# A change to a kernel

A Trainium2 kernel in raw Bass. Each change is traced through the code before it is run; then its result is given, and at the end why.

## The inputs

The reference program's inputs, by name, type and shape:

~~~text
L0_attn_x: float32 [4, 1024, 128]
L0_attn_slope_rate: float32 [8, 1, 1]
L0_attn_qkvu_w: float32 [512, 128]
L0_attn_qkvu_b: float32 [512]
L0_attn_out_w: float32 [128, 128]
L0_attn_out_b: float32 [128]
L0_attn_theta: float32 [8, 1, 16]
L0_ffn_wqkv: float32 [2, 128, 1536]
L0_ffn_q_scale: float32 [2, 64]
L0_ffn_k_scale: float32 [2, 64]
L0_ffn_wo: float32 [2, 512, 128]
L0_ffn_ln_g: float32 [2, 128]
L0_ffn_ln_b: float32 [2, 128]
L0_ffn_w1: float32 [2, 128, 682]
L0_ffn_b1: float32 [2, 682]
L0_ffn_w2: float32 [2, 341, 128]
L0_ffn_b2: float32 [2, 128]
L1_attn_wave_w: float32 [16, 128]
L1_attn_wave_b: float32 [16]
L1_attn_kernel_w: float32 [512, 128]
L1_attn_kernel_b: float32 [512]
L1_attn_out_w: float32 [128, 128]
L1_ffn_gate_w: float32 [128, 8]
L1_ffn_gate_b: float32 [8]
L1_ffn_w1: float32 [8, 128, 128]
L1_ffn_b1: float32 [8, 128]
L1_ffn_w2: float32 [8, 128, 128]
L1_ffn_b2: float32 [8, 128]
L1_ffn_w3: float32 [8, 128, 128]
L1_ffn_b3: float32 [8, 128]
~~~

## The kernel

This version passes the check below. Parts that the changes do not touch are left out, as marked.

~~~python
import math
from contextlib import ExitStack
import concourse.bass as bass
from concourse import mybir
F32 = mybir.dt.float32
BF16 = mybir.dt.bfloat16
I32 = mybir.dt.int32
U32 = mybir.dt.uint32
ALU = mybir.AluOpType
ACT = mybir.ActivationFunctionType
AXX = mybir.AxisListType.X
P = 128
B, N, D = 4, 1024, 128
T = N // P
BLK = 512
J = N // BLK
TB = BLK // P
LN_EPS = 1e-5
H, HD = 8, 16
G = 2
RMS_EPS = 1e-6
TWO_PI_HI, TWO_PI_MID, TWO_PI_LO = 6.28125, 0.0019350051879882812, 3.0199159819e-07
PI_IN = 3.1415925
ROUND = 12582912.0
LAYERS, HB, DH, WIN = 2, 8, 64, 64
INNER = HB * DH
PAIRS = HB // 2
HID = int(D * 4 * 2 / 3)
FB = -(-HID // P)
FW = [min(P, HID - P * i) for i in range(FB)]
HALF = P // 2
MASKED = -1e30
S, KS = 33, 64
CW = 2 * H + H * S
SC = 3
NCH = S // SC
CHUNKS = T * NCH
BCH = TB * NCH
GB = 6
LAG = 2
HALF_TABLE = 2 * NCH - 1
E_ = 8
EARLY = B - 1
def ap3(tensor_ap, dims):
    return bass.AP(tensor=tensor_ap.tensor, offset=tensor_ap.offset, ap=[tensor_ap.ap[0]] + [list(d) for d in dims])
def plan(steps):
    where, nxt, turns = {}, {}, {}
    for part_, b, what, *a in steps:
        for key, pool in KEYS[part_][what](*a):
            i = nxt.get(pool, 0)
            bank = pool[i % len(pool)]
            nxt[pool] = i + 1
            where[(b, *key)] = (bank, turns.get(bank, 0))
            turns[bank] = turns.get(bank, 0) + 1
    return where, turns
PROJ, SCORE, TURN, CB = ("pa", "pb"), ("sc",), ("ta", "tb"), ("c0", "c1")
FIRST_AT = (0.0, 27.61, 55.22, 82.83)
SECOND_AT = (0.0, 27.61, 55.22, 82.83)
TAIL_AT = 21.94
SECOND_LAYER = 9.0
OPENING_AT = (-10.02, -8.96, -8.18, -7.82, -7.49, -7.26, -7.09, -6.96, -6.78, -6.42, -6.24, -6.23, -5.49, -4.17, -3.83, -3.72, -3.41, -3.27, -3.2, -2.79, -2.78, -2.77, -2.76, -2.75, -2.49, -2.42, -2.27, -2.26, -2.25, -2.24, -2.23, -2.22, -2.19, -2.18, -2.13, -0.83)
DENSE_AT = ((5.59, 5.61, 5.89, 6.03, 6.23, 6.61), (9.33, 9.57, 9.81, 9.82, 10.54, 10.77), (14.63, 14.84, 15.16, 15.84, 16.08, 16.75, 17.15, 17.74), (18.22, 18.4, 18.45, 19.2, 19.51, 19.63, 20.16, 20.81))
HEAD_AT = ((17.93, 17.99, 18.0, 18.13, 18.14, 18.21, 19.38), (21.23, 21.24, 22.92, 23.7, 24.34, 25.36))
CHUNK = (0, 8, 9, 30, 45, 60, 75, 88)
CHUNK_AT = (19.61, 21.76, 23.16, 28.75, 33.26, 37.56, 41.27, 45.64)
SUM_LAG = 0.42
AT = {
# ... lines 68 to 71 left out
NORMS = (0, 1, 2, 3, 4, 6, 5, 7)
def norm_steps(m):
    return [("mean", m), ("var", m)]
def feed_forward_steps(l, j):
    return norm_steps(2 + 2 * l + j) + [("ff", l, j, f) for f in range(FB)] + [("down", l, j)]
def opening_steps():
    steps = [("zero",), ("xT",)] + [("kq", i) for i in range(2 * J * G)] + [("vu",), ("kt",), ("u",), ("KV",), ("E", 0), ("E", 1), ("heads", 0), ("E", 2), ("heads", 1)]
    steps += [("square", 0), ("E", 3), ("heads", 2), ("rms", 0), ("heads", 3), ("y", 0), ("square", 1), ("ao", 0), ("rms", 1), ("mean", 0), ("y", 1), ("var", 0), ("ao", 1)]
    return steps + [("mean", 1), ("shift", 0, 0), ("var", 1), ("shift", 0, 1)]
def first_times(e):
    at = AT[e]
    out = [(time + at["opening"], step) for time, step in zip(OPENING_AT, opening_steps())]
    for l in range(LAYERS):
# ... lines 85 to 87 left out
        for j in range(J):
            if e != "act":
                out.append((SECOND_LAYER * l + TB * j + TB - 1 + at["wo"], ("wo", l, j)))
            steps = feed_forward_steps(l, j)
            if l == LAYERS - 1:
                steps += norm_steps(6 + j)
            out += [(time + at["dense"], step) for time, step in zip(DENSE_AT[J * l + j], steps)]
            if l == 0:
                out.append((out[-1][0] + 0.1, ("shift", 1, j)))
    return out
def chunk_time(n):
    k = max(i for i in range(len(CHUNK) - 1) if n >= CHUNK[i])
    return CHUNK_AT[k] + (CHUNK_AT[k + 1] - CHUNK_AT[k]) * (n - CHUNK[k]) / (CHUNK[k + 1] - CHUNK[k])
def second_times():
    lag = {"acc": SUM_LAG, "cT": SUM_LAG + 0.05, "co": SUM_LAG + 0.1}
    out = []
    for j in range(J):
        out += list(zip(HEAD_AT[j], second_head(j)))
    out.append((HEAD_AT[0][-1], ("w", 0)))
    for what, *a in second_steps()[HEAD:]:
        if what not in ("x2t", "wk", "pos"):
            out.append((chunk_time(when(what, *a)) + lag.get(what, 0), (what, *a)))
    return out
def schedule(e):
    out = []
    for b in range(B):
        out += [(FIRST_AT[b] + time, ("first", b, *step)) for time, step in first_times(e)]
        out += [(SECOND_AT[b] + time, ("second", b, *step)) for time, step in second_times() if b < B - 1 or time < TAIL_AT]
    return [step for _, step in sorted(out, key=lambda x: x[0])] + tail_steps()
def when(what, *a):
    if what == "w":
        return NCH * (a[0] - 1) + NCH // 2
    return BCH * (a[0] + 1) - 1 if what in ("cT", "co") else a[0]
def second_head(j):
    return [("x2t", j)] + [("wk", t) for t in range(TB * j, TB * (j + 1))] + [("pos", j)]
def second_steps():
    steps = second_head(0) + [("w", 0)]
    for n in range(CHUNKS + LAG):
        if n < CHUNKS:
            steps.append(("g", n))
            if n % NCH == NCH // 2 and n // NCH + 1 < T:
                steps.append(("w", n // NCH + 1))
        if n >= LAG:
            steps.append(("acc", n - LAG))
            if (n - LAG + 1) % BCH == 0:
                j = (n - LAG) // BCH
                steps += [("cT", j), ("co", j)]
        if n == HALF_TABLE - GB:
            steps += second_head(1)
    return steps
HEAD = 2 + TB + 1
OUT_A = (T, T, T, TB)
POS, POS_IDX = 11, 8
CLEAR = 14
GATING_0 = (1, 3, 12)
GATING_AT = (16, 18, 22, 24, 30, 36, 50)
QE = E_ * EARLY * J
QL = QE + E_
QA = QL + E_
def expert_part(q):
    if q < QE:
        m, k = divmod(q, E_ * J)
        return k // J, m, k % J
    return (q - QE) % E_, EARLY, (q - QE) // E_
def gating_steps(m):
    return [("x3T", m, j) for j in range(J)] + [("lg", m, j) for j in range(J)] + [("soft", m), ("rank", m), ("iT", m)]
def moe_steps(q0, q1, stages):
    out = []
    for q in range(q0, q1 + max(stages.values())):
        for what, lag in stages.items():
            if q0 <= q - lag < q1:
                out.append((what, q - lag))
    return out
def merge(main, side):
    out, done = [], 0
    for i, step in enumerate(main):
        out.append(step)
        while done < len(side) and (done + 1) * len(main) <= (i + 1) * len(side):
            out.append(side[done])
            done += 1
    return out + side[done:]
def tail_steps():
# ... lines 170 to 174 left out
    for i, step in enumerate(moe_steps(0, QE, {**products, "vs": 5})):
        beside.append(step)
        m, k = divmod(i, 4 * E_ * J)
        if m == 0 and k in GATING_0:
            beside.append(gating_steps(0)[4 + GATING_0.index(k)])
        if m + 1 < EARLY and k in GATING_AT:
            beside.append(gating_steps(m + 1)[GATING_AT.index(k)])
    beside += [("x3T", EARLY, 0), ("lg", EARLY, 0)] + moe_steps(QE, QL, products)
    last = moe_steps(QL, QA, products)
    behind = [("x3T", EARLY, 1), ("lg", EARLY, 1)] + last[:3] + [("soft", EARLY), ("rank", EARLY)]
    for i, step in enumerate(last[3:]):
        behind.append(step)
        if i % 2 and i < 2 * TB:
            behind.append(("wa", i // 2))
        if step[0] == "y" and step[1] >= QL + 2:
            behind.append(("ws", step[1] - 2))
        if i == 2 * TB:
            behind.append(("iT", EARLY))
    behind += [("ws", QA - 2), ("ws", QA - 1)]
    h = len([x for x in late if x not in done])
    k = len(second) - CLEAR
    return [("moe", B, "load")] + second[:h] + merge(second[h:k], [("moe", B, *x) for x in beside]) + second[k:] + [("moe", B, *x) for x in behind]
FIRST_KEYS = {
# ... lines 198 to 225 left out
SECOND_KEYS = {
    "x2t": lambda j: [(("x2t", j), ("c1",) if j else PROJ)],
    "wk": lambda t: [(("wk", t), ("c1",) if t >= TB else PROJ)],
    "pos": lambda j: [], "w": lambda t: [], "g": lambda n: [], "cT": lambda j: [],
    "acc": lambda n: [(("sum", n // BCH), ("c0",))] if n % BCH == 0 else [],
    "co": lambda j: [(("co", j), ("c1",))],
}
MOE_BANKS = ("pa", "pb", "ta", "tb")
FINAL = ("c0", "c1", "pa", "pb", "ta", "tb", "c0", "c1")
MOE_KEYS = {
# ... lines 236 to 241 left out
KEYS = {"first": FIRST_KEYS, "second": SECOND_KEYS, "moe": MOE_KEYS}
def build(nc, A):
    where, turns = plan(schedule("pe"))
    with ExitStack() as ctx:
        def sb(name, shape, dt=F32):
            return ctx.enter_context(nc.sbuf_tensor(name, shape, dt))
        psum = {n: ctx.enter_context(nc.psum_tensor(n, [P, BLK], F32)) for n in ("pa", "pb", "ta", "tb", "c0", "c1")}
        psum["sc"] = ctx.enter_context(nc.psum_tensor("sc", [P, 2, BLK], F32))
# ... lines 250 to 280 left out
        def col(i, rows=P):
            return cols[0:rows, i:i + 1]
# ... lines 283 to 294 left out
        SIZE_A, SIZE_C = 11264, 10144
# ... lines 296 to 298 left out
        def part(which, *shape):
            n = 1
            for s in shape:
                n *= s
            at = used[which]
            used[which] = at + n
            v = (pool_c if which == "c" else pool_a)[:, at:at + n]
            if len(shape) == 1:
                return v
            names = " ".join(f"d{i}" for i in range(len(shape)))
            return v.rearrange(f"p ({names}) -> p {names}", **{f"d{i}": s for i, s in enumerate(shape)})
        silu4 = part("a", 4, BLK)
# ... lines 311 to 316 left out
        KV = part("a", T, D)
# ... lines 318 to 326 left out
        PT = part("b", 2, PAIRS, 2, P)
# ... lines 328 to 346 left out
        wlh = part("c", 2, S, 2, H)
        gat = part("c", GB, SC, 2 * D)
        zc = part("c", TB, D)
        cT = part("c", BLK)
# ... lines 351 to 371 left out
        def ys(q):
            if QE <= q < QL:
                return ys8[:, q - QE, :]
            return csy[:, (q - QL) % 4, :] if q >= QL + 4 else ys4[:, (q - QL if q >= QL else q) % 4, :]
        def indT(m, at, n):
            return (vm[0:E_] if m == EARLY else wq[0:E_, N * m:N * (m + 1)])[:, at:at + n]
        mw = rot.rearrange("p l t a w c -> p l (t a w c)").rearrange("p l (e i d) -> p (l e) i d", i=4, d=D)
        rk1 = lnc[:, 0, :].rearrange("p (t e f) -> p t e f", t=T, e=E_)
        rk2 = lnc[:, 1, :].rearrange("p (t e f) -> p t e f", t=T, e=E_)
        def lgS(m):
            return (x1, xb)[m % 2][0:E_, 1:1 + N]
        vacc = sb("vacc", [P, E_])
        ones = sb("ones", [P, 1])
        wsum = keyT.rearrange("p a b c d -> p (a b c d)").rearrange("p (e d) -> p e d", e=E_)
        v8 = lnq[0:E_, 0, 0:D]
        assert max(used["a"], used["b"]) <= SIZE_A and used["c"] <= SIZE_C, used
        posr = pool_c[:, 0:N]
        ang = pool_c[:, N:3 * N].rearrange("p (g n) -> p g n", g=G)
        kk = pool_c[:, 3 * N:5 * N].rearrange("p (g n) -> p g n", g=G)
        rbase = pool_c[:, 5 * N:7 * N].rearrange("p (t c) -> p t c", t=T)
        qkscale = pool_c[:, 7 * N:7 * N + 512].rearrange("p (l c) -> p l c", l=LAYERS)
        tri = pool_c[:, 8 * N:8 * N + P]
        tables = [nc.dram_tensor(f"rows_of_x2_{i}", (N + 1, 2 * D), F32, kind="Internal").ap() for i in range(2)]
        x3_dram = nc.dram_tensor("x3_of_all", (B * N, D), F32, kind="Internal").ap()
        PER = {
            "x_loaded": 16, "a_rot": 8, "a_scan": 16, "a_state": 2, "a_zero": 1, "a_att": 1, "a_square": 2, "a_rstd": 2, "a_y": 3,
            "a_ln_square": 2, "a_ln_rstd": 2, "a_ln_out": 2, "ln_square": 6, "ln_rstd": 6, "ln_out": 6,
            "b_shift": 8, "b_square": 32, "b_ss": 32, "b_rn": 32, "b_sin": 16, "b_qk": 16,
            "b_max": 16, "b_recip": 16, "b_mix0": 256, "b_mix1": 256, "b_newton": 48, "c_newton": 8, "f_shift": 9, "f_edge": 1, "f_hn": 4, "f_res": 2,
            "c_silu": 2, "c_act": 4, "c_pos": 2 * POS, "c_w": T, "c_table0": 48, "c_table1": 48, "c_prod": CHUNKS, "c_acc": CHUNKS - J,
            **{f"c_gather{i}": 16 * SC * -(-(CHUNKS - i) // GB) for i in range(GB)},
            "c_z": 2, "c_bn": 16, "c_rstd": 4, "c_x3": 8, "c_saved0": 16, "c_saved1": 16,
        }
        SEM = {n: ctx.enter_context(nc.semaphore(n)) for n in PER}
        MOE = {n: ctx.enter_context(nc.semaphore(f"d_{n}")) for n in ("x3", "max", "exp", "rank", "relu", "experts", "weighted", "sum")}
        filled = {n: ctx.enter_context(nc.semaphore(f"{n}_filled")) for n in psum}
        drained = {n: ctx.enter_context(nc.semaphore(f"{n}_drained")) for n in psum}
        loaded0 = ctx.enter_context(nc.semaphore("first_weights_loaded"))
        loaded = ctx.enter_context(nc.semaphore("weights_loaded"))
        setup = {n: ctx.enter_context(nc.semaphore(f"setup_{n}")) for n in ("dve", "act", "pool", "ready")}
        last = {n: ctx.enter_context(nc.semaphore(f"final_{n}")) for n in ("filled", "vacc", "turned", "v8", "bn", "rstd", "newton", "out_a", "out_v", "stored")}
        def reach(eng, sem, value):
            if not isinstance(value, int) or value > 0:
                eng.wait_ge(sem, value)
                if not isinstance(value, int) and eng in (nc.gpsimd, nc.sync):
                    apart(eng)
        def apart(eng):
            eng.nop(nofuse=True)
        def norm(name, m):
            return ("a_" if m < 2 else "") + "ln_" + name, NORMS.index(m) - (0 if m < 2 else 2)
        def wait_norm(eng, name, m, b):
            sem, n = norm(name, m)
            wait(eng, sem, b, n + 1)
        def wait(eng, name, b, n):
            reach(eng, SEM[name], b * PER[name] + n)
        def wait_filled(eng, key, b):
            if b < 0:
                return
            bank, n = where[(b, *key)]
            reach(eng, filled[bank], n + 1)
            return psum[bank]
        def wait_drained(eng, key, b):
            if b >= 0:
                bank, n = where[(b, *key)]
                reach(eng, drained[bank], n + 1)
        def wait_free(eng, key, b):
            bank, n = where[(b, *key)]
            reach(eng, drained[bank], n)
            return psum[bank]
        def full(key, b):
            return filled[where[(b, *key)][0]]
        def empty(key, b):
            return drained[where[(b, *key)][0]]
        def moe_filled(eng, *key):
            return wait_filled(eng, key, B)
        def moe_drained(eng, *key):
            wait_drained(eng, key, B)
        def moe_free(eng, *key):
            return wait_free(eng, key, B)
        def moe_full(*key):
            return full(key, B)
        def moe_empty(*key):
            return empty(key, B)
        def run(eng, first, second, moe, order="pe"):
            for part_, b, *s in schedule(order):
                if part_ == "first":
                    first(b, *s)
                elif part_ == "second":
                    second(b, *s)
                else:
                    moe(*s)
        def chunk_added(eng, b, n):
            if n % BCH == BCH - 1:
                wait_filled(eng, ("sum", n // BCH), b)
            else:
                wait(eng, "c_acc", b, n + 1 - n // BCH)
        def attention_half(eng, b, j):
            if j:
                return wait_filled(eng, ("att",), b)[:, j, :]
            wait(eng, "a_att", b, 1)
            return psum["sc"][:, 0, :]
        def gel(l, j, f):
            return (lnc, lnq)[f % 2][:, (2 + 2 * l + j) % 2, :]
        weight_loads = A["loads"](locals())
        n_first = 5
        n_loads = len(weight_loads) - n_first
        def at_start(b):
            return isinstance(b, int) and b == 0
        block = ctx.enter_context(nc.Block())
        @block.sync
        def _(sp):
            sp.wait_ge(setup["ready"], 1)
            def first(b, what, *a):
                if what == "xT" and not at_start(b):
                    wait(sp, "a_y", b - 1, 3)
                    sp.dma_start(xtok[:], A["batch"](A["x"], b)).then_inc(SEM["x_loaded"], 16)
                elif what == "v":
                    l, n = a
                    wait_drained(sp, ("vp", l, n), b)
                    i = T * l + n
                    for rows, at in ((slice(0, HALF), i % 3), (slice(HALF, P), (i + 1) % 3)):
                        sp.dma_start(vmix[rows, at], vring[rows, n % 2]).then_inc(SEM[f"b_mix{n % 2}"], 16)
            def second(b, what, *a):
                if what == "x2t":
                    j, = a
                    wait_drained(sp, ("x2t", j), b)
                    table = tables[b % 2]
                    if b > 1:
                        wait(sp, "c_prod", b - 1, 0)
                    landed, half = SEM[f"c_table{j}"], x2tok[:, TB * j:TB * (j + 1), :]
                    rows = table[:, D:2 * D]
                    sp.dma_start(table[1 + BLK * j:1 + BLK * (j + 1), 0:D].rearrange("(t p) d -> p t d", p=P), half).then_inc(landed, 16)
                    sp.dma_start(rows[BLK * j:BLK * (j + 1)].rearrange("(t p) d -> p t d", p=P), half).then_inc(landed, 16)
                    if j == 0:
                        sp.dma_start(table[0:1, 0:D], x2tok[0:1, 0, :]).then_inc(landed, 16)
                    else:
                        sp.dma_start(rows[N:N + 1], x2tok[P - 1:P, T - 1, :]).then_inc(landed, 16)
                elif what == "co":
                    j, = a
                    wait(sp, "c_x3", b, TB * (j + 1))
                    sp.dma_start(A["batch"](A["flat"](x3_dram), b)[:, TB * j:TB * (j + 1), :], x3[:, TB * j:TB * (j + 1), :]).then_inc(SEM[f"c_saved{j}"], 16)
            def load_x3(m):
                for j in range(J):
                    sp.wait_ge(SEM[f"c_saved{j}"], 16 * (m + 1))
                if m:
                    moe_filled(sp, "x3T", m - 1, J - 1)
                else:
                    wait(sp, "a_y", B - 1, 3)
                sp.dma_start(xtok[:], A["batch"](x3_dram, m)).then_inc(MOE["x3"], 16)
            def moe(what, *a):
                if what == "load":
                    load_x3(0)
                    wait(sp, "b_qk", B - 1, LAYERS * T)
                    for e in range(E_):
                        sp.dma_start(mw[:, e, 0:3, :], A["experts"][e]).then_inc(MOE["experts"], 16)
                        sp.dma_start(mw[:, e, 3, :], A["everywhere"](A["b3"], D * e, D)).then_inc(MOE["experts"], 16)
                elif what == "x3T" and a[1] == J - 1 and a[0] + 1 < EARLY:
                    load_x3(a[0] + 1)
# ... lines 530 to 532 left out
            for dst, src in weight_loads[n_first:]:
                sp.dma_start(dst, src).then_inc(loaded, 16)
            run(sp, first, second, moe)
            for i in range(B * J):
                g, j = divmod(i, J)
                sp.wait_ge(last["out_a"], sum(OUT_A[:g]) + (OUT_A[g] if j else TB))
                if j:
                    sp.wait_ge(last["out_v"], T * (g + 1) - sum(OUT_A[:g + 1]))
                sp.dma_start(A["outv"](i), fin[:, TB * i:TB * (i + 1), :]).then_inc(last["stored"], 16)
            for j in range(J):
                sp.wait_ge(SEM[f"c_saved{j}"], 16 * B)
            sp.wait_ge(last["stored"], 16 * B * J)
        @block.gpsimd
        def _(pool):
            pool.sem_inc(setup["ready"], 1)
            nc.gpsimd.memset(x1[:, 0:1], 0.0)
            nc.gpsimd.memset(xb[:, 0:1], 0.0)
            nc.gpsimd.memset(xm[:, 0:1], 0.0)
            nc.gpsimd.memset(keyT[:], 0.0)
            nc.gpsimd.memset(none[:], 0.0)
            nc.gpsimd.memset(vmix[:], 0.0)
            nc.gpsimd.memset(vacc[:], 0.0)
            nc.gpsimd.memset(ones[:], 1.0)
            nc.gpsimd.memset(meanw[:], 1.0 / D).then_inc(setup["pool"], 1)
            pool.wait_ge(setup["pool"], 1)
            def first(b, what, *a):
                if what in ("S", "O"):
                    wait_filled(pool, (what, *a), b)
            def gather(b, n):
                if n == 0:
                    wait(pool, "c_table0", b, 48)
                if n % BCH == 0:
                    wait(pool, "c_pos", b, POS * (n // BCH) + POS_IDX)
                if n == HALF_TABLE:
                    wait(pool, "c_table1", b, 48)
                if n >= GB:
                    chunk_added(pool, b, n - GB)
                else:
                    chunk_added(pool, b - 1, CHUNKS - 1 - (CHUNKS - 1 - n) % GB)
                prev, of = (n - 1, b) if n else (CHUNKS - 1, b - 1)
                if of >= 0:
                    wait(pool, f"c_gather{prev % GB}", of, 16 * SC * (prev // GB + 1))
                t, c = divmod(n, NCH)
                for s in range(SC):
                    pool.indirect_dma_start(
                        gat[:, n % GB, s, :], None, tables[b % 2],
                        bass.IndirectOffsetOnAxis(ap=idx[:, t, SC * c + s:SC * c + s + 1], axis=0),
                    ).then_inc(SEM[f"c_gather{n % GB}"], 16)
            def second(b, what, *a):
                if what == "pos" and a[0] == 0:
                    for n in range(GB - 1):
                        gather(b, n)
                elif what == "g":
                    n = a[0] + GB - 1
                    if n < CHUNKS:
                        gather(b, n)
            def moe(what, *a):
                pass
            run(pool, first, second, moe)
        @block.scalar
        def _(act):
            act.wait_ge(setup["ready"], 1)
            act.wait_ge(loaded0, 16 * n_first)
            def angles():
                act.wait_ge(setup["dve"], 8)
                for g in range(G):
                    nc.scalar.activation(csT[:, g, :], ang[:, g, :], ACT.Sin).then_inc(setup["act"], 1)
            def decays():
                act.wait_ge(loaded, 16 * n_loads)
                for h in range(H):
                    nc.scalar.activation(emask[:, h % 4, h // 4, :], tri, ACT.Exp, scale=slope[:, h:h + 1])
                nc.scalar.activation(es[:], slope_c[:], ACT.Exp).then_inc(setup["act"], 1)
            def log_exp():
                nc.scalar.preload_act_table_set("natural_log_exp_and_others")
            def copy_out(key, dst, b, view=None):
                src = wait_filled(act, key, b)
                nc.scalar.copy(dst, src[:, :] if view is None else view(src)).then_inc(empty(key, b), 1)
            def tiles(n):
                return lambda s: s[:, :].rearrange("p (a b) -> p a b", a=n)
            def first(b, what, *a):
                if what == "xT":
# ... lines 614 to 711 left out
            def second(b, what, *a):
                if what == "x2t":
                    j, = a
                    wait(act, f"c_saved{j}", b, 0)
                    copy_out(("x2t", j), x2tok[:, TB * j:TB * (j + 1), :], b, tiles(TB))
                elif what == "pos":
                    j, = a
                    ts = slice(TB * j, TB * (j + 1))
                    wait_drained(act, ("wk", TB * (j + 1) - 1), b)
                    wait(act, "c_pos", b - 1, POS * (j + 1))
                    nc.scalar.activation(wk[:, ts], wk[:, ts], ACT.Silu).then_inc(SEM["c_silu"], 1)
                    wait(act, "c_silu", b, j + 1)
                    nc.scalar.activation(sgt[:, 0, ts], wk[:, ts, 0:H], ACT.Sigmoid).then_inc(SEM["c_act"], 1)
                    nc.scalar.activation(sgt[:, 1, ts], wk[:, ts, H:2 * H], ACT.Tanh).then_inc(SEM["c_act"], 1)
                    log_exp()
                elif what == "cT":
                    copy_out(("sum", a[0]), cT[:, :], b)
                elif what == "co":
                    j, = a
                    src = wait_filled(act, ("co", j), b)
                    nc.scalar.activation(zc[:], src[:, :].rearrange("p (a b) -> p a b", a=TB), ACT.Silu).then_inc(empty(("co", j), b), 1)
                    log_exp()
                    token_rstd(SEM["c_rstd"], lambda: wait(act, "c_bn", b, T * (j + 1)), lambda: wait(act, "c_rstd", b, 2 * j + 1), TB * j)
            def moe(what, *a):
                if what == "x3T":
                    m, j = a
                    src = moe_filled(act, "x3T", m, j)
                    nc.scalar.copy(x3T[:, m, BLK * j:BLK * (j + 1)], src[:, :]).then_inc(moe_empty("x3T", m, j), 1)
                elif what == "lg":
                    m, j = a
                    src = moe_filled(act, "lg", m, j)
                    if j == 0 and m >= 2:
                        moe_filled(act, "pT", m - 2)
                    nc.scalar.activation(lgS(m)[:, BLK * j:BLK * (j + 1)], src[0:E_, :], ACT.Identity, bias=gb[:]).then_inc(moe_empty("lg", m, j), 1)
                elif what == "soft":
                    m, = a
                    act.wait_ge(MOE["max"], 3 * m + 1)
                    nc.scalar.activation(lgS(m), lgS(m), ACT.Exp, bias=lgs[:, m, 0:1], accum_out=lgs[:, m, 1:2]).then_inc(MOE["exp"], 1)
                elif what == "iT":
                    m, = a
                    for j in range(J):
                        src = moe_filled(act, "iT", m, j)
                        nc.scalar.copy(indT(m, BLK * j, BLK), src[0:E_, :]).then_inc(moe_empty("iT", m, j), 1)
                elif what == "h1":
                    q, = a
                    src = moe_filled(act, "h1", q)
                    nc.scalar.activation(h1s[:, q % 2, :], src[:, :], ACT.Relu, bias=col(C1 + expert_part(q)[0])).then_inc(moe_empty("h1", q), 1)
                elif what == "h2":
                    q, = a
                    src = moe_filled(act, "h2", q)
                    nc.scalar.activation(h2s[:, q % 2, :], src[:, :], ACT.Relu, bias=col(C2 + expert_part(q)[0])).then_inc(moe_empty("h2", q), 1)
                elif what == "y":
                    q, = a
                    moe_drained(act, "y", q)
                    nc.scalar.activation(ys(q), ys(q), ACT.Relu).then_inc(MOE["relu"], 1)
            def token_rstd(sem, stats, logs, at):
                ts = slice(at, at + TB)
                stats()
                nc.scalar.activation(rst[:, 0, ts], mv[:, ts, 1], ACT.Ln, bias=col(EPS)).then_inc(sem, 1)
                logs()
                nc.scalar.activation(rst[:, 1, ts], rst[:, 0, ts], ACT.Exp, scale=-0.5).then_inc(sem, 1)
# ... lines 773 to 785 left out
        def _(dve):
            V = nc.vector
# ... lines 788 to 803 left out
            def shift(dst, src, j, sem):
                V.tensor_copy(dst[0:64], src[0:64, 1 + BLK * j:1 + BLK * (j + 1)]).then_inc(SEM[sem], 1)
                V.tensor_copy(dst[64:P], src[64:P, BLK * j:BLK * (j + 1)]).then_inc(SEM[sem], 1)
            def block_of(x, j):
                return x[:, 1 + BLK * j:1 + BLK * (j + 1)]
            def polish(r, x, t, sem, done):
                V.scalar_tensor_tensor(t, x, -0.5, r, ALU.mult, ALU.mult).then_inc(sem, 1)
                done(1)
                V.tensor_tensor(t, t, r, ALU.mult).then_inc(sem, 1)
                done(2)
                V.scalar_tensor_tensor(r, t, 1.5, r, ALU.add, ALU.mult).then_inc(sem, 1)
                done(3)
# ... lines 816 to 974 left out
                    src = wait_filled(dve, key, b)
                    dst = block_of(xb, j)
                    V.scalar_tensor_tensor(dst, src[:, :], col(B2 + l), block_of(xm, j), ALU.add, ALU.add).then_inc(empty(key, b), 1)
                    if l == LAYERS - 1:
                        wait_drained(dve, key, b)
                        V.tensor_tensor(dst, dst, block_of(x1, j), ALU.add).then_inc(SEM["f_res"], 1)
            def normalize(b, l, t):
                i = T * l + t
                wait(dve, "b_rn", b, 2 * i + 2)
                polish(ssq[:, t % 2, 1, :], ssq[:, t % 2, 0, :], newt[:, 0:16], SEM["b_newton"], lambda k: wait(dve, "b_newton", b, 3 * i + k))
                for w, key in enumerate((("qp", l, t), ("kp", l, t))):
                    src = wait_filled(dve, key, b)
                    V.tensor_tensor(qn[:, t % 2, w, :].rearrange("p (h d) -> p h d", h=HB), src[:, :].rearrange("p (h d) -> p h d", h=HB),
                                    ap3(ssq[:, t % 2, 1, HB * w:HB * (w + 1)], [[1, HB], [0, DH]]), ALU.mult).then_inc(empty(key, b), 1)
            def rotate(b, l, t):
                i = T * l + t
                wait_drained(dve, ("kp", l, t), b)
                if i:
                    wait_filled(dve, ("kT", *divmod(i - 1, T)), b)
                own = qn[:, t % 2]
                V.tensor_tensor(r2.rearrange("p w h (s d) -> p w h s d", s=2), bass.AP(tensor=own.tensor, offset=own.offset + 32, ap=[own.ap[0], [INNER, 2], [DH, HB], [-32, 2], [1, 32]]),
                                ap3(rot[:, l, t, 1, 0, :], [[DH, 2], [0, HB], [32, 2], [1, 32]]), ALU.mult).then_inc(SEM["b_sin"], 1)
                wait(dve, "b_sin", b, i + 1)
                V.tensor_tensor(own.rearrange("p w (h d) -> p w h d", h=HB), own.rearrange("p w (h d) -> p w h d", h=HB),
                                ap3(rot[:, l, t, 0, 0, :], [[DH, 2], [0, HB], [1, DH]]), ALU.mult).then_inc(SEM["b_qk"], 1)
            def token_polish(at, sem, done):
                ts = slice(at, at + TB)
                V.tensor_scalar(rst[:, 0, ts], mv[:, ts, 1], LN_EPS, None, ALU.add).then_inc(sem, 1)
                done(1)
                polish(rst[:, 1, ts], rst[:, 0, ts], newt[:, 0:TB], sem, lambda k: done(1 + k))
            def second(b, what, *a):
                if what == "wk":
                    t, = a
                    wait(dve, "c_w", b - 1, t + 1)
                    src = wait_filled(dve, ("wk", t), b)
                    V.tensor_tensor(wk[:, t, :], src[:, 0:CW], cb[:], ALU.add).then_inc(empty(("wk", t), b), 1)
                elif what == "pos":
                    positions(b, *a)
                elif what == "w":
                    t, = a
                    wait(dve, "c_pos", b, POS * (t // TB + 1))
                    wait(dve, "c_prod", b - (t < 2), NCH * (t - 1 + (T if t < 2 else 0)))
                    for c in range(2):
                        ins = V.tensor_tensor(
                            wlh[:, t % 2, :, c, :], ap3(wk[:, t, 2 * H:], [[1, S], [S, H]]),
                            ap3(frac[:, S * t:, c], [[2, S], [0, H]]), ALU.mult)
                    ins.then_inc(SEM["c_w"], 1)
                elif what == "g":
                    n, = a
                    t, c = divmod(n, NCH)
                    if c == 0:
                        wait(dve, "c_w", b, t + 1)
                    wait(dve, f"c_gather{n % GB}", b, 16 * SC * (n // GB + 1))
                    g4 = gat[:, n % GB].rearrange("p s (c h d) -> p (s c) h d", c=2, h=H)
                    wv = ap3(wlh[:, t % 2, SC * c, 0, :], [[H, 2 * SC], [1, H], [0, HD]])
                    V.tensor_tensor(g4, g4, wv, ALU.mult).then_inc(SEM["c_prod"], 1)
                elif what == "co":
                    j, = a
                    wait_drained(dve, ("co", j), b)
                    V.tensor_tensor(zc[:], zc[:], x2tok[:, TB * j:TB * (j + 1), :], ALU.add).then_inc(SEM["c_z"], 1)
                    wait(dve, "c_z", b, j + 1)
                    for t in range(TB * j, TB * (j + 1)):
                        V.bn_stats(bn[:, t, :], zc[:, t % TB, :]).then_inc(SEM["c_bn"], 1)
                    wait(dve, "c_bn", b, T * j + TB)
                    apart(dve)
                    for t in range(TB * j, TB * (j + 1)):
                        V.bn_aggr(mv[:, t, :], bn[:, t, :]).then_inc(SEM["c_bn"], 1)
                    wait(dve, "c_rstd", b, 2 * j + 2)
                    token_polish(TB * j, SEM["c_newton"], lambda k: wait(dve, "c_newton", b, 4 * j + k))
                    wait(dve, f"c_table{j}", b, 48)
                    for t in range(TB * j, TB * (j + 1)):
                        V.tensor_scalar(x3[:, t, :], zc[:, t % TB, :], mv[:, t, 0:1], rst[:, 1, t:t + 1], ALU.subtract, ALU.mult).then_inc(SEM["c_x3"], 1)
            def moe(what, *a):
                if what == "soft":
                    m, = a
                    moe_drained(dve, "lg", m, J - 1)
                    V.tensor_reduce(lgs[:, m, 0:1], lgS(m), AXX, ALU.max, negate=True).then_inc(MOE["max"], 1)
                    dve.wait_ge(MOE["exp"], m + 1)
                    V.reciprocal(lgs[:, m, 2:3], lgs[:, m, 1:2]).then_inc(MOE["max"], 1)
                    dve.wait_ge(MOE["max"], 3 * m + 2)
                    V.tensor_scalar(lgS(m), lgS(m), lgs[:, m, 2:3], None, ALU.mult).then_inc(MOE["max"], 1)
                    src = moe_filled(dve, "pT", m)
                    V.tensor_copy(prT[:, m], src[:, 0:T * E_].rearrange("p (t e) -> p t e", t=T)).then_inc(moe_empty("pT", m), 1)
                elif what == "rank":
                    ranks(*a)
                elif what == "wa":
                    i, = a
                    dve.wait_ge(MOE["rank"], 7 * B)
                    dve.wait_ge(MOE["relu"], QL)
                    for e in range(E_):
                        weigh(E_ * i + e, QE + e, i, E_ * (i - 1) + e)
                elif what == "ws":
                    q, = a
                    dve.wait_ge(MOE["relu"], q + 1)
                    for i in range(TB):
                        n = E_ * TB + TB * (q - QL) + i
                        weigh(n, q, i, n - 1 if i else E_ * (TB - 1) + q - QL)
                elif what == "y":
                    q, = a
                    src = moe_filled(dve, "y", q)
                    V.tensor_tensor(ys(q).rearrange("p (t c) -> p t c", t=TB), src[:, :].rearrange("p (t c) -> p t c", t=TB),
                                    ap3(mw[:, expert_part(q)[0], 3, :], [[0, TB], [1, D]]), ALU.add).then_inc(moe_empty("y", q), 1)
            def weigh(n, q, i, last_of):
                e, m, j = expert_part(q)
                y, w = ys(q)[:, P * i:P * (i + 1)], wt[:, m, TB * j + i, e:e + 1]
                if last_of < 0:
                    ins = V.tensor_scalar(wsum[:, e, :], y, w, None, ALU.mult)
                else:
                    dve.wait_ge(MOE["weighted"], last_of + 1)
                    ins = V.scalar_tensor_tensor(wsum[:, e, :], y, w, wsum[:, e, :], ALU.mult, ALU.add)
                ins.then_inc(MOE["weighted"], 1)
            def positions(b, j):
                ts = slice(TB * j, TB * (j + 1))
                p4, l4, f4 = pos[:, ts], lo[:, ts], frac.rearrange("p (t s) c -> p t s c", t=T)[:, ts]
                wait(dve, "c_act", b, 2 * (j + 1))
                wait(dve, "c_w", b - 1, TB * (j + 1))
                def step(i, ins):
                    ins.then_inc(SEM["c_pos"], 1)
                    wait(dve, "c_pos", b, POS * j + i)
                def spread(k):
                    return ap3(fp[:, k, ts], [[1, TB], [0, S]])
                step(1, V.tensor_reduce(fp[:, 0:2, ts], sgt[:, 0:2, ts], AXX, ALU.add))
                step(2, V.tensor_scalar(fp[:, 2, ts], fp[:, 0, ts], 15.0 / H, 1.0, ALU.mult, ALU.add))
                step(3, V.scalar_tensor_tensor(fp[:, 3, ts], fp[:, 1, ts], 16.0 / H, base[:, ts], ALU.mult, ALU.add))
                step(4, V.tensor_tensor(p4, ap3(sidx[:], [[0, TB], [1, S]]), spread(2), ALU.mult))
                step(5, V.tensor_tensor(p4, p4, spread(3), ALU.add))
                step(6, V.tensor_scalar(p4, p4, 0.0, N - 1.0, ALU.max, ALU.min))
                step(7, V.tensor_scalar(l4, p4, 0.5, ROUND, ALU.subtract, ALU.add))
                wait(dve, f"c_gather{(BCH * (j + 1) - 1) % GB}", b - 1, 16 * SC * ((BCH * (j + 1) - 1) // GB + 1))
                step(POS_IDX, V.tensor_scalar(idx[:, ts], l4, ROUND, 1.0, ALU.subtract, ALU.add))
                step(9, V.scalar_tensor_tensor(f4[:, :, :, 1], l4, ROUND, p4, ALU.subtract, ALU.subtract))
                step(10, V.tensor_scalar(f4[:, :, :, 0], f4[:, :, :, 1], 1.0, None, ALU.add))
                V.tensor_scalar(f4[:, :, :, 1], f4[:, :, :, 1], -1.0, None, ALU.mult).then_inc(SEM["c_pos"], 1)
            def ranks(m):
                other = ap3(prT[:, m], [[E_, T], [0, E_], [1, E_]])
                own = ap3(prT[:, m], [[E_, T], [1, E_], [0, E_]])
                moe_drained(dve, "pT", m)
                def step(i, ins):
                    ins.then_inc(MOE["rank"], 1)
                    dve.wait_ge(MOE["rank"], 7 * m + i)
                step(1, V.tensor_tensor(rk1, other, own, ALU.is_gt))
                step(2, V.tensor_tensor(rk2, other, own, ALU.is_equal))
                step(3, V.tensor_tensor(rk2, rk2, ap3(ties[:], [[0, T], [E_, E_], [1, E_]]), ALU.mult))
                step(4, V.tensor_tensor(rk1, rk1, rk2, ALU.add))
                step(5, V.tensor_reduce(cnt[:, m], rk1.rearrange("p t e f -> p (t e) f"), AXX, ALU.add))
                step(6, V.tensor_scalar(ind[:, m], cnt[:, m], 1.5, None, ALU.is_lt))
                V.tensor_tensor(wt[:, m], ind[:, m].rearrange("p (t e) -> p t e", t=T), prT[:, m], ALU.mult).then_inc(MOE["rank"], 1)
            run(dve, first, second, moe, "dve")
            dve.wait_ge(MOE["sum"], 1)
            V.tensor_copy(vacc[:], psum["sc"][:, 0, 0:E_]).then_inc(last["vacc"], 1)
            dve.wait_ge(last["turned"], 1)
            V.tensor_copy(v8[:], psum["sc"][0:E_, 1, 0:D]).then_inc(last["v8"], 1)
            def final_bank(i):
                return psum[FINAL[i // TB]][:, P * (i % TB):P * (i % TB + 1)]
            def final_stats(g):
                dve.wait_ge(last["filled"], g + 1)
                for i in range(T * g, T * (g + 1)):
                    V.bn_stats(fbn[:, i, :], final_bank(i)).then_inc(last["bn"], 1)
                dve.wait_ge(last["bn"], 2 * T * g + T)
                for i in range(T * g, T * (g + 1)):
                    V.bn_aggr(fmv[:, i, :], fbn[:, i, :]).then_inc(last["bn"], 1)
            def final_norm(g):
                ts = slice(T * g, T * (g + 1))
                dve.wait_ge(last["rstd"], 2 * g + 2)
                V.tensor_scalar(frs[:, 0, ts], fmv[:, ts, 1], LN_EPS, None, ALU.add).then_inc(last["newton"], 1)
                dve.wait_ge(last["newton"], 5 * g + 1)
                polish(frs[:, 1, ts], frs[:, 0, ts], ftmp[:, ts], last["newton"], lambda k: dve.wait_ge(last["newton"], 5 * g + 1 + k))
                V.scalar_tensor_tensor(fnb[:, ts], fmv[:, ts, 0], -1.0, frs[:, 1, ts], ALU.mult, ALU.mult).then_inc(last["newton"], 1)
                for i in range(T * g + OUT_A[g], T * (g + 1)):
                    V.tensor_scalar(fin[:, i, :], final_bank(i), fmv[:, i, 0:1], frs[:, 1, i:i + 1], ALU.subtract, ALU.mult).then_inc(last["out_v"], 1)
# ... lines 1145 to 1150 left out
        def _(pe):
            pe.wait_ge(setup["ready"], 1)
            pe.wait_ge(loaded0, 16 * n_first)
            pe.wait_ge(setup["pool"], 1)
            pe.wait_ge(setup["dve"], 1)
            PE = nc.tensor
            mm = PE.matmul
            def turn_tiles(out, src, n=TB):
                for i in range(n):
                    ins = PE.transpose(out[:, P * i:P * (i + 1)], src(i), ident[:])
                return ins
            def first(b, what, *a):
# ... lines 1163 to 1275 left out
                elif what == "turn":
                    l, n = a
                    wait(pe, "b_qk", b, T * l + n + 1)
                    for w, name in enumerate(("qT", "kT")):
                        out = wait_free(pe, (name, l, n), b)
                        parts = [x[:, P * i:P * (i + 1)] for x in (qn[:, n % 2, w, :], r2[:, w].rearrange("p h d -> p (h d)")) for i in range(PAIRS)]
                        for k, x in enumerate(parts):
                            ins = mm(out[:, P * (k % PAIRS):P * (k % PAIRS + 1)], x, ident[:], start=(k == 0), stop=(k == len(parts) - 1),
                                     is_transpose=True, skip_group_check=True)
                        ins.then_inc(full((name, l, n), b), 1)
# ... lines 1286 to 1337 left out
            def block_of(x, j):
                return x[:, 1 + BLK * j:1 + BLK * (j + 1)]
# ... lines 1340 to 1353 left out
            def second(b, what, *a):
                if what == "x2t":
                    j, = a
                    wait_norm(pe, "out", 6 + j, b)
                    out = wait_free(pe, ("x2t", j), b)
                    turn_tiles(out, lambda i: x2[:, BLK * j + P * i:BLK * j + P * (i + 1)]).then_inc(full(("x2t", j), b), 1)
                elif what == "wk":
                    t, = a
                    out = wait_free(pe, ("wk", t), b)
                    mm(out[:, 0:CW], x2[:, P * t:P * (t + 1)], wc[:], start=True, stop=True).then_inc(full(("wk", t), b), 1)
                elif what == "acc":
                    n, = a
                    j, i = divmod(n, BCH)
                    if i == 0:
                        wait_free(pe, ("sum", j), b)
                    out = psum[where[(b, "sum", j)][0]]
                    wait(pe, "c_prod", b, n + 1)
                    c = P * (i // NCH)
                    parts = [gat[:, n % GB, s, D * h:D * (h + 1)] for s in range(SC) for h in range(2)]
                    for k, x in enumerate(parts):
                        ins = mm(out[:, c:c + P], x, ident[:], start=(i == 0 and k == 0),
                                 stop=(i == BCH - 1 and k == len(parts) - 1), is_transpose=True, skip_group_check=True)
                    ins.then_inc(SEM["c_acc"] if i < BCH - 1 else full(("sum", j), b), 1)
                elif what == "co":
                    j, = a
                    wait_drained(pe, ("sum", j), b)
                    apart(pe)
                    out = wait_free(pe, ("co", j), b)
                    for i in range(TB):
                        ins = mm(out[:, P * i:P * (i + 1)], cT[:, P * i:P * (i + 1)], ow2[:], start=True, stop=True)
                    ins.then_inc(full(("co", j), b), 1)
            def moe(what, *a):
                if what == "x3T":
                    m, j = a
                    if m < EARLY:
                        pe.wait_ge(MOE["x3"], 16 * (m + 1))
                    else:
                        wait(pe, "c_x3", B - 1, TB * (j + 1))
                    out = moe_free(pe, "x3T", m, j)
                    turn_tiles(out, lambda i: (xtok if m < EARLY else x3)[:, TB * j + i, :]).then_inc(moe_full("x3T", m, j), 1)
                elif what == "lg":
                    m, j = a
                    moe_drained(pe, "x3T", m, j)
                    apart(pe)
                    out = moe_free(pe, "lg", m, j)
                    mm(out[0:E_, :], gw[:], x3T[:, m, BLK * j:BLK * (j + 1)], start=True, stop=True).then_inc(moe_full("lg", m, j), 1)
                elif what == "soft":
                    m, = a
                    pe.wait_ge(MOE["max"], 3 * m + 3)
                    out = moe_free(pe, "pT", m)
                    apart(pe)
                    for t in range(T):
                        ins = PE.transpose(out[:, E_ * t:E_ * (t + 1)], lgS(m)[:, P * t:P * (t + 1)], ident[0:E_, 0:E_])
                    ins.then_inc(moe_full("pT", m), 1)
                elif what == "iT":
                    m, = a
                    pe.wait_ge(MOE["rank"], 7 * (m + 1))
                    for j in range(J):
                        out = moe_free(pe, "iT", m, j)
                        for i in range(TB):
                            t = TB * j + i
                            ins = PE.transpose(out[0:E_, P * i:P * (i + 1)], ind[:, m, E_ * t:E_ * (t + 1)], ident[:])
                        ins.then_inc(moe_full("iT", m, j), 1)
                elif what in ("h1", "h2", "y", "vs"):
                    expert(what, *a)
# ... lines 1419 to 1449 left out
            def final_tiles(g):
                return [(psum[FINAL[2 * g + j]][:, P * i:P * (i + 1)], BLK * j + P * i) for j in range(J) for i in range(TB)]
            def final_rows(g):
                for out, at in final_tiles(g):
                    PE.matmul(out, x3T[:, g, at:at + P], ident[:], start=(at % BLK == 0), stop=False, is_transpose=True, skip_group_check=True)
            def final_sums(g):
                for out, at in final_tiles(g):
                    ins = mm(out, indT(g, at, P), v8[:], start=False, stop=(at % BLK == BLK - P), skip_group_check=True)
                ins.then_inc(last["filled"], 1)
# ... lines 1459 to 1476 left out
def kernel(**inputs):
# ... lines 1478 to 1493 left out
    def pad(a, n, axis):
        width = [(0, 0)] * a.ndim
        width[axis] = (0, n - a.shape[axis])
        return np.pad(a, width)
# ... lines 1498 to 1511 left out
    phase = np.tile(np.repeat(np.array([np.pi / 2, 0.0], np.float32), HD), 4).reshape(P, 1)
# ... lines 1513 to 1551 left out
    for name, a in host.items():
        arrays[f"in_{name}"] = a
        dram[name] = nc.dram_tensor(f"in_{name}", a.shape, mybir.dt.from_np(a.dtype), kind="ExternalInput").ap()
    out = nc.dram_tensor("out", (B, N, D), F32, kind="ExternalOutput").ap()
    def everywhere(row, n):
        return bass.AP(tensor=row.tensor, offset=row.offset, ap=[[0, P], [1, n]])
    def loads(v):
        full = lambda n: (v[n][:], dram[n])
        out_ = [(v["posr"], everywhere(dram["posr"], N))] + [full(n) for n in ("cols", "ident", "wkq", "kqb")]
        for n in ("vub", "slope"):
            out_.append((v[n][:], everywhere(dram[n], dram[n].shape[0])))
        out_ += [(v["tri"], dram["tri"])] + [full(n) for n in ("wvu", "slope_c", "blockd", "ow1", "band")]
        out_ += [(v["qkscale"].rearrange("p l c -> p (l c)"), everywhere(dram["qkscale"], LAYERS * 256)), (v["rbase"], dram["rbase"])]
        out_ += [full(n) for n in ("wqkv", "wo", "w1", "w2", "wc", "ow2", "gw", "gb", "base")]
        for n in ("cb", "sidx"):
            out_.append((v[n][:], everywhere(dram[n], dram[n].shape[0])))
        for i in range(2):
            for at in (0, D):
                out_.append((v["tables"][i][BLK:N + 1, at:at + D], dram["x"][0, 0:N + 1 - BLK]))
        out_.append((v["ties"][:].rearrange("p a b -> p (a b)"), everywhere(dram["ties"], E_ * E_)))
        return out_
    def batch_of(t, b):
        rows_ = t[b * N:(b + 1) * N] if isinstance(b, int) else t[bass.ds(b * N, N)]
        return rows_.rearrange("(t p) d -> p t d", p=P)
    A = {"x": dram["x"].rearrange("b n d -> (b n) d"), "loads": loads, "batch": batch_of, "flat": lambda t: t,
# ... lines 1577 to 1583 left out
~~~

## The check

Each version is built for the chip and then run in the instruction-level simulator with its race detector on. The run must end, and the outputs must be finite and agree with the reference within bounds. A version can fail by a data race, a semaphore race, a deadlock, NaN or inf, wrong values, a read of memory that it has not written, or a refusal by the build. The simulator fills memory that was never written with NaN and refuses most reads of bytes that still belong to an earlier tile.

## Change 1, to the kernel above

~~~diff
--- before.py
+++ after.py
@@ -555,9 +555,12 @@
             nc.gpsimd.memset(ones[:], 1.0)
             nc.gpsimd.memset(meanw[:], 1.0 / D).then_inc(setup["pool"], 1)
             pool.wait_ge(setup["pool"], 1)
+            due = []
             def first(b, what, *a):
                 if what in ("S", "O"):
                     wait_filled(pool, (what, *a), b)
+                    while due:
+                        gather(*due.pop(0))
             def gather(b, n):
                 if n == 0:
                     wait(pool, "c_table0", b, 48)
@@ -571,7 +574,7 @@
                     chunk_added(pool, b - 1, CHUNKS - 1 - (CHUNKS - 1 - n) % GB)
                 prev, of = (n - 1, b) if n else (CHUNKS - 1, b - 1)
                 if of >= 0:
-                    wait(pool, f"c_gather{prev % GB}", of, 16 * SC * (prev // GB + 1))
+                    wait(pool, f"c_gather{prev % GB}", of, 16 * (SC * (prev // GB) + SC - 1))
                 t, c = divmod(n, NCH)
                 for s in range(SC):
                     pool.indirect_dma_start(
@@ -585,7 +588,9 @@
                 elif what == "g":
                     n = a[0] + GB - 1
                     if n < CHUNKS:
-                        gather(b, n)
+                        due.append((b, n))
+                    while len(due) > (2 if n < CHUNKS - 1 else 0):
+                        gather(*due.pop(0))
             def moe(what, *a):
                 pass
             run(pool, first, second, moe)
~~~

### Trace

1. The diff has three hunks, all in the Pool block.
- Hunk 1 adds the Python list `due` and makes the `S`/`O` steps of `first` drain it. This moves the issue position of gathers into `gat`, which signal `c_gather0..5`.
- Hunk 2 lowers one wait on `c_gather{prev % GB}` from `16 * SC * (prev // GB + 1)` to `16 * (SC * (prev // GB) + SC - 1)`.
- Hunk 3 queues `(b, n)` in `due` and pops while more than two are held, or down to none from n = CHUNKS-1 on. No buffer, bank or shape changes.

2. Constants: S=33, SC=3, NCH=11, T=8, so CHUNKS=88 and BCH=44. GB=6. `pos` for j=0 still gathers 0..4 directly.

3. Order in `due`. At g(0), n=5 is queued and nothing pops. At g(1) the list is 5, 6. At g(2) it is 5, 6, 7, and 5 pops. In the middle, g(40) queues 45 and 43 pops, unless an S or O step drained earlier. At g(82), n=87 and 87 < 87 is false, so 85, 86 and 87 all go. From g(83) the list is empty. Every chunk is issued once, in ascending order. `gather` is defined after `first`, but both exist before `run`, so the name resolves.

4. Could a later issue starve a consumer? Without an S/O drain, chunk n is issued at g(n-3), still before g(n) in Pool's order. Its slot wait is `chunk_added(pool, b, n - GB)`. For n=43 that needs acc(37), which follows products already gathered. At an S step between g(k) and g(k+1), chunks up to k+3 are issued, while PE in the same order has reached about acc(k-2). That leaves five chunks on the PE side. DVE follows its own order, whose offsets are in unprinted `AT` lines, and `first_times` is partly left out; no cycle follows from the printed lines.

5. Is the end of a batch kept apart from the next one? Chunk 87 is issued at g(82), about 41.27 + 7·4.37/13 = 43.62. The next batch's `pos` 0 is at 27.61 + 18.21 = 45.82. `due` is empty by then, so `prev, of = (CHUNKS - 1, b - 1)` names a gather already issued.

6. Does data still arrive before use? DVE g(n) keeps `wait(dve, f"c_gather{n % GB}", b, 16 * SC * (n // GB + 1))`, the full 48 per use. With n=5, b=0 that is 48 on `c_gather5`. Products therefore read landed rows, and PE reads `gat` after `c_prod`.

7. Does the lowered wait weaken reuse of `idx` or the tables? `positions` waits on chunk 43 or 87 only. Its cover for earlier chunks formerly came from Pool's chain. DVE itself, however, took the full wait of each chunk of the earlier batch at its g step, and first-half chunks are long consumed at 45.82. Tables of b-2 are guarded by `wait(sp, "c_prod", b - 1, 0)`, meaning all products of b-2. Slot reuse is guarded by `chunk_added`. No byte hazard shows.

8. Now the lowered wait itself. For n=1, prev=0: Pool waits for `c_gather0` >= 16·(0+2) = 32. The increments come from three indirect DMAs of chunk 0, each `.then_inc(SEM[f"c_gather{n % GB}"], 16)`, issued back to back with nothing between them. For n=44, prev=43: 16·(3·7+2) = 368 on `c_gather1`, where the full value is 384. For n=87, prev=86: 16·(3·14+2) = 704 on `c_gather2`, full value 720.

9. Which increments meet 32? The Trainium skill's DMA page says each of up to 16 engines posts its own part, that nothing orders DMAs across engines, and that with two DMAs in flight on one semaphore a later one's early increments can fill the count. So 32 may come from s=0 and s=1, from s=0 and s=2, or from parts of all three. Issue on one Pool queue does not close this.

10. Was that so before? The old threshold of 48 required every increment issued so far on that semaphore, leaving only one set able to meet it. Other printed multi-DMA waits, `c_table` at 48 and `loaded` at `16 * n_loads`, also take the total. The new one stops short with a third DMA still outstanding. This holds at the first use, n=1 of batch 0, and at later gathers.

11. Weighing: step 8's partial threshold over three unordered DMAs is met first and on every schedule. Data values look guarded by the full DVE waits, so wrong numbers are unlikely, and a deadlock from deferral is only possible through unprinted offsets. The forecast is that the race detector reports a semaphore race on `c_gather0`.

Verdict before the run: it fails with a semaphore race (chance of passing: 21 in 100).

### Result

The version failed with a semaphore race.

~~~text
SemaphoreRace: Pool (I-445) waits for semaphore $139 c_gather0 >= 32, which can be met by Pool (I-436) (incremented it to 16), Pool (I-439) (incremented it to 32) and also by Pool (I-439) (incremented it to 32), Pool (I-442) (incremented it to 48): on hardware the wait may pass after either.
~~~

## Trying a fix

Steps 8 to 10 found it: I-445's wait for 32 on `c_gather0` can be met through I-439 or I-442, which raises it to 48. The repair must count all `SC` increments; restoring that threshold does so for every `prev`, while the `due` deferral stays.

~~~diff
--- before.py
+++ after.py
@@ -575,5 +575,5 @@
                 prev, of = (n - 1, b) if n else (CHUNKS - 1, b - 1)
                 if of >= 0:
-                    wait(pool, f"c_gather{prev % GB}", of, 16 * (SC * (prev // GB) + SC - 1))
+                    wait(pool, f"c_gather{prev % GB}", of, 16 * SC * (prev // GB + 1))
                 t, c = divmod(n, NCH)
                 for s in range(SC):
~~~

At n=1 the threshold is 48, the total of all increments issued so far on `c_gather0`, so only one set can meet it; later chunks follow the same count. The previous chunk is already issued, so this wait adds no cycle. The remaining risk is the deferral: Pool may wait for an S or O bank while DVE still needs a queued chunk, which depends on `AT` offsets left out. Three chunks issued ahead of g(k) make that less likely. Chance of passing: 84 in 100.

The patched version passed the check.

The run confirms that the message is gone and that the retained `due` queue ends in the simulator without the deadlock left open by the forecast, which rested on left-out `AT` lines; the patched version was not run on a chip. The patch cures the fault by counting every increment. That was not the only possible repair, though the try says it "must" be: a separate semaphore for the third DMA, on which DVE waits too, would also leave one set for the threshold of two DMAs. It gives up the lowered wait: chunk n's gathers can no longer be issued while the last DMA of chunk n-1 is outstanding.

## Why change 1 failed

The rule that decides the case comes from the message: a wait is refused when different sets of increments can meet it. Here the third DMA's increment is ordered neither after the wait nor after the increments of the other two. Before the change, the threshold `16 * SC * (prev // GB + 1)` took the semaphore's whole total so far, so only one set could meet it.

A chip would probably get the right data even in the failing version (not run). DVE still waited the full `16 * SC * (n // GB + 1)` before reading `gat`, `chunk_added` guards slots, and DVE had itself taken those waits before rewriting `idx`. The ambiguous wait only paces Pool.

The trace in hindsight. The forecast of the trace was right, for the cause that the message reports. Steps 8 and 9 decided it. Recounted, 368 of 384 for chunk 43 and 704 of 720 for chunk 86 hold, as do the queue trips and the 43.62 against 45.82. Step 4 rested on the left-out `AT` lines and left deadlock open. The failing run does not settle that, but the patched version keeps the `due` queue and ran to its end in the simulator, so the deferral makes no deadlock there.

To carry over. When a wait on a semaphore shared by several DMAs in flight is lowered below their total, check which subsets of increments reach the new value. An increment left uncounted is safe if it is ordered after the wait or after the increments that the wait counts. Otherwise wait for the whole total, or give the other DMAs a separate semaphore and make each consumer of the data of both groups wait on both.
